# Transformer layer with differential attention and a mixture of experts

A Trainium2 kernel in raw Bass, and a series of changes to it. Each change is traced through the code, then its result is given.

The kernel runs five stages in turn: `project` makes rotated queries, keys and values, `attend` does the differential attention, `route` applies the output projection and the gating, `experts` runs the feed-forward and `scatter` adds the weighted results to the residual. In each stage the sync, gpsimd, scalar, vector and tensor queues run their own loops inside one block and meet only through counting semaphores. Many semaphores get a head start so that the first waits on a ring of buffers pass, and such waits carry an added constant. Queries and keys are kept as three bf16 parts in DRAM scratch and loaded into four slots of `q_stack` and `k_stack`, where `project` zeroes `k_stack` and puts rows of ones from row `PRODUCTS` on. Every DMA adds 16, and sync's closing waits take the full counts.

## The inputs

The reference program's inputs, by name, type and shape:

~~~text
L0_attn_x: float32 [16, 1024, 256]
L0_attn_Wq: float32 [256, 256]
L0_attn_Wk: float32 [256, 256]
L0_attn_Wv: float32 [256, 256]
L0_attn_Wo: float32 [256, 256]
L0_attn_lambda_q1: float32 [8]
L0_attn_lambda_k1: float32 [8]
L0_attn_lambda_q2: float32 [8]
L0_attn_lambda_k2: float32 [8]
L0_attn_subln_g: float32 [16]
L0_ffn_gate_w: float32 [32, 256]
L0_ffn_gate_b: float32 [32]
L0_ffn_w1: float32 [32, 257, 1024]
L0_ffn_w2: float32 [32, 1025, 256]
~~~

## The kernel

This version passes the check below. Parts that the changes do not touch are left out, as marked.

~~~python
import math
from contextlib import ExitStack
import numpy as np
import concourse.bass as bass
from concourse import mybir
F32 = mybir.dt.float32
BF16 = mybir.dt.bfloat16
ALU = mybir.AluOpType
ACT = mybir.ActivationFunctionType
AX = mybir.AxisListType
P = 128
S, D = 1024, 256
HEADS, HD = 16, 8
QKH = 2 * HEADS
VD = 2 * HD
EXPERTS, HIDDEN, TOPK = 32, 1024, 8
TILES = S // P
KC = D // P
HALF = S // 2
PARTS = 3
PAIR = 2
STACK_BUFS = 4
QUAD = 4
STACK = 6 * HD
PRODUCTS = 2 * STACK
LAMBDA_INIT = 0.8 - 0.6 * math.exp(-0.3 * 12)
SCALE = HD ** -0.5
EPS = 1e-5
THETA = 0.0001
SWAP = [i ^ 1 for i in range(32)]
def stack_loads(queue, q_scr, k_scr, first_head, q_stack, k_stack, loaded):
    heads_q = q_scr[bass.ds(first_head, QUAD)].rearrange("(pair c) r d s -> c (r d) pair s", c=2)
    heads_k = k_scr[bass.ds(first_head, QUAD)].rearrange("(pair c) r d s -> c (r d) pair s", c=2)
    for c in range(2):
        row = STACK * c
        for parts in (3, 2, 1):
            rows = parts * HD
            queue.dma_start(q_stack[row:row + rows, :, :], heads_q[c, 0:rows]).then_inc(loaded, 16)
            row += rows
        row = STACK * c
        for part, copies in enumerate((3, 2, 1)):
            for _ in range(copies):
                queue.dma_start(k_stack[row:row + HD, :, c, :],
                                heads_k[c, part * HD:(part + 1) * HD]).then_inc(loaded, 16)
                row += HD
STACK_DMAS = 2 * (3 + 6)
class Build:
    def __init__(self, nc, io, batches, ctx):
        self.nc, self.io, self.B = nc, io, batches
        def shared(name, shape):
            return ctx.enter_context(nc.sbuf_tensor(name, shape, F32))
# ... lines 52 to 56 left out
        def scratch(name, shape, dtype):
            return nc.dram_tensor(name, shape, dtype).ap()
# ... lines 59 to 67 left out
    def project(self):
        nc, io, B = self.nc, self.io, self.B
        CHUNKS = 2 * KC
        RING = CHUNKS
        pairs = B // 2
        with ExitStack() as ctx:
            def sb(name, shape, dt=F32):
                return ctx.enter_context(nc.sbuf_tensor("pr_" + name, shape, dt))
            def sem(name):
                return ctx.enter_context(nc.semaphore("pr_" + name))
# ... lines 78 to 92 left out
            ps_t = ctx.enter_context(nc.psum_tensor("pr_ps_t", [P, 2, HALF], F32))
            ps_q = ctx.enter_context(nc.psum_tensor("pr_ps_q", [P, 2, S], F32))
            ps_v = ctx.enter_context(nc.psum_tensor("pr_ps_v", [P, 2, 2 * D], F32))
# ... lines 96 to 102 left out
            swap_done, sin_done, add_done, rest_done = sem("swap_done"), sem("sin_done"), sem("add_done"), sem("rest_done")
            part1_done, part2_done, part3_done = sem("part1_done"), sem("part2_done"), sem("part3_done")
            parts_stored = [sem(f"parts_stored{j}") for j in range(RING)]
            v_stored = [sem("v_stored0"), sem("v_stored1")]
            dve_step, pool_step, passed = sem("dve_step"), sem("pool_step"), sem("passed")
            x = io["x"].rearrange("b (t p) d -> b p t d", p=P)
            CONSTS, LATER = 6, 7 + PAIR + P // VD
            block = ctx.enter_context(nc.Block())
            def batches(eng, slot, drain):
                def pair(i, first, last):
                    for u in range(2):
                        for ch in range(CHUNKS):
                            slot(2 * i + u, i, u, ch, lambda lag: not first or CHUNKS * u + ch >= lag, not last or u == 0,
                                 not last)
                pair(0, True, pairs == 1)
                if pairs > 2:
                    with eng.Fori(1, pairs - 1) as i:
                        pair(i, False, False)
                if pairs > 1:
                    pair(pairs - 1, False, True)
                drain()
            @block.sync
            def _(sp):
# ... lines 126 to 131 left out
                sp.dma_start(x_in[:, 1], x[1]).then_inc(x_loaded[1], 16)
                sp.dma_start(self.wo_in[:], io["Wo"].rearrange("(k p) n -> p k n", p=P)).then_inc(later_loaded, 16)
                for h in range(P // VD):
                    sp.dma_start(self.gain[h * VD:(h + 1) * VD], io["subln_g"].rearrange("(d o) -> d o", o=1)).then_inc(
                        later_loaded, 16)
                sp.dma_start(self.gate_w[:], io["gate_wt"].rearrange("(k p) e -> p k e", p=P)).then_inc(later_loaded, 16)
                for j in range(PAIR):
                    sp.dma_start(self.gate_b[j * EXPERTS:(j + 1) * EXPERTS], io["gate_b"].rearrange("(e o) -> e o", o=1)).then_inc(
                        later_loaded, 16)
                sp.dma_start(self.one_hot[:], io["one_hot"]).then_inc(later_loaded, 16)
                sp.dma_start(self.b1[:], io["w1"][:, D, :]).then_inc(later_loaded, 16)
                sp.dma_start(self.b2[:], io["w2"][:, HIDDEN, :]).then_inc(later_loaded, 16)
                sp.wait_ge(cleared, 1)
                sp.wait_ge(ones_set, 1)
                for c in range(2):
                    row = PRODUCTS + PARTS * c
                    sp.dma_start(self.k_stack[row:row + PARTS, :, :, c, :].rearrange("r u pair s -> r (u pair) s"),
                                 ones[:].unsqueeze(1).to_broadcast([PARTS, 2 * STACK_BUFS, S])).then_inc(later_loaded, 16)
                def load(n, u):
                    sp.wait_ge(xn_ready, n - 1)
                    sp.dma_start(x_in[:, u], x[bass.ds(n, 1)].rearrange("o p t d -> (o p) t d")).then_inc(x_loaded[u], 16)
                def batch(n, u, more):
                    if more:
                        load(n + 3, 1 - u)
                    for ch in range(CHUNKS):
                        scr = self.q_scr if ch < KC else self.k_scr
                        heads = P // HD
                        sp.wait_ge(part3_done, CHUNKS * n + ch + 1 + 2)
                        dst = scr[bass.ds(n * QKH + (ch % KC) * heads, heads)]
                        for r in range(PARTS):
                            sp.dma_start(dst[:, r], parts[:, ch, r, :]).then_inc(parts_stored[ch], 16)
                        if ch == 1:
                            sp.wait_ge(v_copied, CHUNKS * (n + 1) + 2)
                            sp.dma_start(self.v_scr[bass.ds(n * HEADS, HEADS)].rearrange("h p m -> p h m"),
                                         v_out[:, u].rearrange("p (h m) -> p h m", h=HEADS)).then_inc(v_stored[u], 16)
                load(2, 0)
                if pairs > 2:
                    with sp.Fori(0, pairs - 2) as i:
                        for u in range(2):
                            batch(2 * i + u, u, True)
                for n in range(B - 4, B):
                    u = n - (B - 4)
                    for ch in (0, KC):
                        sp.wait_ge(parts_stored[ch], 16 * PARTS * 2)
                    stack_loads(sp, self.q_scr, self.k_scr, QUAD * u, self.q_stack[:, u], self.k_stack[:, u], stacks_loaded)
                    batch(n, n % 2, n + 3 < B)
                sp.wait_ge(later_loaded, 16 * LATER)
                sp.wait_ge(stacks_loaded, 16 * STACK_DMAS * STACK_BUFS)
                for j in range(RING):
                    sp.wait_ge(parts_stored[j], 16 * PARTS * (B + 1))
                for u in range(2):
                    sp.wait_ge(v_stored[u], 16 * (pairs + 1))
            @block.gpsimd
            def _(pool):
                nc.gpsimd.memset(eps[:], EPS).then_inc(pool_set, 1)
                nc.gpsimd.memset(minus_half[:], -0.5).then_inc(pool_set, 1)
                nc.gpsimd.memset(zeros[:], 0.0).then_inc(pool_set, 1)
                nc.gpsimd.memset(ones[:], 1.0).then_inc(ones_set, 1)
                nc.gpsimd.memset(self.k_stack[:].bitcast(F32), 0.0).then_inc(cleared, 1)
                pool.wait_ge(pool_set, 3)
                pool.wait_ge(ones_set, 1)
                pool.wait_ge(cleared, 1)
                pool.sem_inc(part3_done, 2)
                def scale(m):
                    pool.wait_ge(var_done, m + 1)
                    nc.gpsimd.tensor_tensor(var[:], mean_var[:, :, 1], eps[:], ALU.add).then_inc(pool_step, 1)
                    pool.wait_ge(pool_step, 3 * m + 1)
                    if not (isinstance(m, int) and m == 0):
# ... lines 200 to 209 left out
                def slot(n, i, u, ch, has, more, more2):
# ... lines 211 to 213 left out
                    pool.wait_ge(swap_done, c + 1)
                    nc.gpsimd.tensor_tensor(swapped[:, ch % 2], swapped[:, ch % 2], sin[:], ALU.mult).then_inc(sin_done, 1)
                    if has(3):
                        third_part(c - 3, (ch - 3) % RING)
# ... lines 218 to 221 left out
                scale(1)
                pool.wait_ge(const_loaded, 16 * CONSTS)
                batches(pool, slot, drain)
            @block.scalar
            def _(act):
# ... lines 227 to 240 left out
                def copy_transposed(m, u, j):
                    if j == 0:
                        act.wait_ge(v_done, CHUNKS * (m - 1) + 8)
                    act.wait_ge(t_done, 4 * m + j + 1)
                    nc.scalar.copy(xn_t[:, u, j % KC, (j // KC) * HALF:(j // KC + 1) * HALF], ps_t[:, j % 2]).then_inc(
                        t_copied, 1)
                def first_part(c, n, ch):
                    act.wait_ge(add_done, c + 1 + 2)
                    act.wait_ge(parts_stored[ch], 16 * PARTS * (n + 1))
                    nc.scalar.copy(parts[:, ch, 0], rotated[:, ch % 2]).then_inc(part1_done, 1)
                def second_part(c, ch):
                    act.wait_ge(rest_done, c + 1 + 2)
                    nc.scalar.copy(parts[:, ch, 1], rest[:, ch % 2]).then_inc(part2_done, 1)
                def slot(n, i, u, ch, has, more, more2):
# ... lines 255 to 262 left out
                    if ch == 0:
                        act.wait_ge(v_stored[u], 16 * i + 16)
                    act.wait_ge(v_done, CHUNKS * n + ch + 1 + 8)
                    v_view = v_out[:, u].rearrange("p (m k) -> p k m", k=TILES)
                    nc.scalar.copy(v_view[:, 2 * ch:2 * ch + 2, :],
                                   ps_v[:, ch % 2].rearrange("p (k m) -> p k m", k=2)).then_inc(v_copied, 1)
                    if ch == 0 and more:
                        normalise(n + 1, 1 - u)
# ... lines 271 to 280 left out
            def _(dve):
# ... lines 282 to 328 left out
                statistics(1, 0, 1)
                dve.wait_ge(const_loaded, 16 * CONSTS)
                batches(dve, slot, drain)
            @block.tensor
            def _(pe):
                pe.sem_inc(v_done, 8)
                pe.wait_ge(const_loaded, 16 * CONSTS)
                def transposes(m, banks):
                    pe.wait_ge(xn_ready, m + 1)
# ... lines 338 to 343 left out
                def slot(n, i, u, ch, has, more, more2):
# ... lines 345 to 355 left out
                    if ch >= 2 and more:
                        transposes(n + 1, (0, 1) if ch == 2 else (2, 3))
                    pe.wait_ge(v_copied, c - 1 + 2)
                    for j in range(2):
                        t = 2 * ch + j
# ... lines 361 to 367 left out
    def attend(self):
        nc, io, B = self.nc, self.io, self.B
        quads = B * QKH // QUAD
        BUFS = STACK_BUFS
        AHEAD = 2
        GROUPS = 2 * TILES
        LAG = 2
        HEAD = 8
        HALVES = 2 * 2 * GROUPS
        SLOTS = 3
        E_BUFS = 8
        E_GROUPS = E_BUFS // 2
        TRIES = QUAD * TILES
        BLK = 32
        BLOCKS = HALF // BLK
        ROW_DMAS = 3
        loops = quads // BUFS - 1
        with ExitStack() as ctx:
            def sb(name, shape, dt=F32):
                return ctx.enter_context(nc.sbuf_tensor("at_" + name, shape, dt))
            def sem(name):
                return ctx.enter_context(nc.semaphore("at_" + name))
# ... lines 390 to 401 left out
            out = sb("out", [P, 2, HALF])
            lam_in, lam_prod = sb("lam_in", [P, 4, HD]), sb("lam_prod", [P, 2, HD])
            lam_dot, lam_exp, neg_lam = sb("lam_dot", [P, 2]), sb("lam_exp", [P, 2]), sb("neg_lam", [P, 1])
            ps_e = ctx.enter_context(nc.psum_tensor("at_ps_e", [P, SLOTS, HALF], F32))
            ps_m = ctx.enter_context(nc.psum_tensor("at_ps_m", [P, 2, S], F32))
            ps_o = ctx.enter_context(nc.psum_tensor("at_ps_o", [P, HALF], F32))
            lam_loaded, lam_dots, lam_exps = sem("lam_loaded"), sem("lam_dots"), sem("lam_exps")
            lam_done, lam_step, ones_set = sem("lam_done"), sem("lam_step"), sem("ones_set")
            stacks_loaded = [sem(f"stacks_loaded{u}") for u in range(BUFS)]
            rows_loaded = [sem(f"rows_loaded{u}") for u in range(BUFS)]
            scores_done, exp_done, sums_done, sums_read = (sem("scores_done"), sem("exp_done"), sem("sums_done"),
                                                           sem("sums_read"))
            tries_done, max_done, max_turned, split_done = (sem("tries_done"), sem("max_done"), sem("max_turned"),
                                                            sem("split_done"))
            max_stored, inverse_done, attn_done, out_done = (sem("max_stored"), sem("inverse_done"), sem("attn_done"),
                                                             sem("out_done"))
            out_stored, pool_step = [sem("out_stored0"), sem("out_stored1")], sem("pool_step")
            ONES = 5
            SPLIT_STEPS, FINISH_STEPS = 4, 10
            block = ctx.enter_context(nc.Block())
            @block.sync
            def _(sp):
                for j, name in enumerate(("lambda_q1", "lambda_k1", "lambda_q2", "lambda_k2")):
                    sp.dma_start(lam_in[:, j], io[name].unsqueeze(0).to_broadcast([P, HD])).then_inc(lam_loaded, 16)
                def load_stacks(n, u):
                    stack_loads(sp, self.q_scr, self.k_scr, QUAD * n, q_stack[:, u], k_stack[:, u], stacks_loaded[u])
                def load_rows(n, u):
                    sp.wait_ge(split_done, n + 1)
                    maxima = self.max_scr[bass.ds(n, 1)]
                    by_block = maxima.rearrange("o r h (t g q) -> g (o h t) r q", t=TILES, q=BLK)
                    for g in range(P // BLK):
                        sp.dma_start(by_block[g], parts[BLK * g:BLK * (g + 1)]).then_inc(max_stored, 16)
                    sp.wait_ge(max_stored, 16 * (P // BLK) * (n + 1))
                    heads = maxima.rearrange("o r (pair c) s -> c (o r) pair s", c=2)
                    for c in range(2):
                        row = PRODUCTS + PARTS * c
                        sp.dma_start(q_stack[row:row + PARTS, u], heads[c]).then_inc(rows_loaded[u], 16)
                    sp.dma_start(v[:, u, :, 0:VD * TILES],
                                 self.v_scr[bass.ds(2 * n, 2)].rearrange("h p m -> p h m")).then_inc(rows_loaded[u], 16)
                def store(n, u):
                    sp.wait_ge(out_done, n + 1)
                    for g in range(QUAD):
                        rows = self.attn_scr[bass.ds(2 * VD * n + VD * (g // 2), VD)]
                        sp.dma_start(rows[:, (g % 2) * HALF:(g % 2 + 1) * HALF],
                                     out[32 * g:32 * g + VD, u % 2]).then_inc(out_stored[u % 2], 16)
                def turn(n, u, load, rows):
                    if rows:
                        load_rows(n + AHEAD, (u + AHEAD) % BUFS)
                    if load:
                        sp.wait_ge(scores_done, HALVES * (n + 1))
                        load_stacks(n + BUFS, u)
                    store(n, u)
                sp.wait_ge(ones_set, ONES)
                for u in range(AHEAD):
                    load_rows(u, u)
                with sp.Fori(0, loops) as i:
                    for u in range(BUFS):
                        turn(BUFS * i + u, u, True, True)
                for u in range(BUFS):
                    turn(BUFS * loops + u, u, False, u < BUFS - AHEAD)
                for u in range(2):
                    sp.wait_ge(out_stored[u], 16 * QUAD * (1 + quads // 2))
            @block.gpsimd
            def _(pool):
                nc.gpsimd.memset(v[:, :, :, VD * TILES:], 1.0).then_inc(ones_set, 1)
                nc.gpsimd.memset(attn_t[:], 0.0).then_inc(ones_set, 1)
                nc.gpsimd.memset(zeros[:], 0.0).then_inc(ones_set, 1)
                nc.gpsimd.memset(sixteen_eps[:], VD * EPS).then_inc(ones_set, 1)
                nc.gpsimd.memset(minus_half[:], -0.5).then_inc(ones_set, 1)
                pool.wait_ge(ones_set, ONES)
                def split(n, base):
                    pool.wait_ge(max_turned, n + 1)
# ... lines 474 to 483 left out
                def finish(n, base):
# ... lines 485 to 507 left out
                    nc.gpsimd.tensor_tensor(attn_t[:, :, 0:VD], attn[:], rms[:].unsqueeze(2).to_broadcast([P, BLOCKS, VD]),
                                            ALU.mult).then_inc(attn_done, 1)
                def turn(n, rows, base):
                    if rows:
                        split(n + AHEAD, base)
# ... lines 513 to 525 left out
            def _(act):
                act.wait_ge(lam_dots, 1)
                nc.scalar.activation(lam_exp[:], lam_dot[:], ACT.Exp).then_inc(lam_exps, 1)
                act.sem_inc(exp_done, SLOTS)
                with act.Fori(0, loops + 1) as i:
                    for u in range(BUFS):
                        n = BUFS * i + u
                        for j in range(HALVES):
                            g, pair, half = j // 4, j // 2 % 2, j % 2
                            act.wait_ge(scores_done, HALVES * n + j + 1)
                            if j % 4 == 0:
                                act.wait_ge(sums_done, GROUPS * n + g + 1 - E_GROUPS + E_GROUPS)
                            nc.scalar.activation(e[:, (2 * g + pair) % E_BUFS, half * HALF:(half + 1) * HALF],
                                                 ps_e[:, (HALVES * u + j) % SLOTS], ACT.Exp, scale=SCALE).then_inc(exp_done, 1)
            @block.vector
            def _(dve):
                dve.wait_ge(lam_loaded, 64)
                for j in range(2):
                    last = nc.vector.tensor_tensor(lam_prod[:, j], lam_in[:, 2 * j], lam_in[:, 2 * j + 1], ALU.mult)
                last.then_inc(lam_step, 1)
                dve.wait_ge(lam_step, 1)
                nc.vector.reduce_sum(lam_dot[:], lam_prod[:], AX.X).then_inc(lam_dots, 1)
                dve.wait_ge(lam_exps, 1)
                nc.vector.tensor_scalar(neg_lam[:], lam_exp[:, 1:2], lam_exp[:, 0:1], -LAMBDA_INIT, ALU.subtract,
                                        ALU.add).then_inc(lam_done, 1)
# ... lines 551 to 565 left out
                def invert(n):
                    dve.wait_ge(sums_read, 2 * n + 2 + 1)
                    nc.vector.reciprocal(inverse[:], sums_t[:, :, :, VD]).then_inc(inverse_done, 1)
                def turn_out(n, u):
                    dve.wait_ge(attn_done, n + 1)
                    dve.wait_ge(out_stored[u % 2], 16 * QUAD * ((n + 2 - u % 2) // 2))
                    nc.vector.transpose(out[:, u % 2], attn_t[:].rearrange("p b d -> p (b d)")).then_inc(out_done, 1)
                def period(n, u, g, tries, rows=True, last_quad=True, this_quad=True):
# ... lines 574 to 605 left out
            def _(pe):
# ... lines 607 to 642 left out
                def period(i, u, g, tries, last_quad=True, this_quad=True):
# ... lines 644 to 647 left out
                    if g == 0 and tries:
                        pe.wait_ge(stacks_loaded[u2], 16 * STACK_DMAS * (i2 + 1))
                    if this_quad:
                        scores(n, u, g, 0)
# ... lines 652 to 661 left out
                for u in range(AHEAD):
                    pe.wait_ge(stacks_loaded[u], 16 * STACK_DMAS)
                    for j in range(TRIES):
                        attempt(u, u, j)
# ... lines 666 to 677 left out
    def route(self):
        nc, io, B = self.nc, self.io, self.B
        merged_t = self.merged_t
        TURN = 4
        ROWS = PAIR * EXPERTS
        turns = B // TURN
        BANKS = TILES // 2
        SIDE = TILES // 2
        TRANSPOSES, MERGES = 4, 3
        TURN_USES = TURN * TRANSPOSES + 2 * MERGES
        with ExitStack() as ctx:
            def sb(name, shape, dt=F32):
                return ctx.enter_context(nc.sbuf_tensor("ro_" + name, shape, dt))
            def sem(name):
                return ctx.enter_context(nc.semaphore("ro_" + name))
# ... lines 693 to 711 left out
            ps_y = ctx.enter_context(nc.psum_tensor("ro_ps_y", [P, TILES, D], F32))
            ps_t = ctx.enter_context(nc.psum_tensor("ro_ps_t", [P, 2, HALF], F32))
            ps_l = ctx.enter_context(nc.psum_tensor("ro_ps_l", [P, S], F32))
# ... lines 715 to 745 left out
            @block.sync
            def _(sp):
                for u in range(2):
                    sp.dma_start(attn[:, u], self.attn_scr[u * D:(u + 1) * D].rearrange("(k p) s -> p k s", p=P)).then_inc(
                        attn_loaded[u], 16)
                    sp.dma_start(x_in[:, u], x[u]).then_inc(x_loaded[u], 16)
                def one(i, u, y, norm, turn, gate, more=True):
                    n = TURN * i + u
                    if y and more:
                        sp.wait_ge(y_done, BANKS * (n + 1))
                        sp.dma_start(attn[:, u % 2], self.attn_scr[bass.ds((n + 2) * D, D)].rearrange(
                            "(k p) s -> p k s", p=P)).then_inc(attn_loaded[u % 2], 16)
                    if gate and u % 2 == 0:
                        q = 2 * i - 2 + u // 2
                        sp.wait_ge(picked_done, q + 1)
                        sp.dma_start(self.pick_scr[bass.ds(ROWS * q, ROWS)], picked[:, u // 2]).then_inc(
                            picked_stored[u // 2], 16)
                    if y:
                        sp.wait_ge(x1_done, 2 * (n + 1))
                        sp.dma_start(self.x1_scr[bass.ds(n * S, S)].rearrange("(t p) d -> p t d", p=P), x1[:, u % 2]).then_inc(
                            x1_stored[u % 2], 16)
                    if y and more:
                        sp.dma_start(x_in[:, u % 2], x[bass.ds(n + 2, 1)].rearrange("o p t d -> (o p) t d")).then_inc(
                            x_loaded[u % 2], 16)
                def weights_for_experts(j):
                    sp.dma_start(self.w1_first[:, j], io["w1"][j, 0:D, :].rearrange("(k p) h -> p k h", p=P)).then_inc(
                        first_loaded, 16)
                    sp.dma_start(self.w2_first[:, j], io["w2"][j, 0:HIDDEN, :].rearrange("(k p) d -> p k d", p=P)).then_inc(
                        first_loaded, 16)
                for u in range(TURN):
                    one(0, u, True, u >= 1, u >= 2, False, more=(turns > 1 or u < TURN - 2))
                if turns > 2:
                    with sp.Fori(1, turns - 1) as i:
                        for u in range(TURN):
                            one(i, u, True, True, True, True)
                for u in range(TURN):
                    if turns > 1:
                        one(turns - 1, u, True, True, True, True, more=u < TURN - 2)
                    weights_for_experts(u)
                for u in range(TURN):
                    one(turns, u, False, u < 1, u < 2, True)
                sp.wait_ge(first_loaded, 2 * 64)
                for u in range(2):
                    sp.wait_ge(x1_stored[u], 16 * (B // 2) + 16)
                    sp.wait_ge(picked_stored[u], 16 * (B // PAIR // 2) + 16)
            @block.gpsimd
            def _(pool):
                nc.gpsimd.memset(eps[:], EPS).then_inc(pool_set, 1)
                nc.gpsimd.memset(minus_half[:], -0.5).then_inc(pool_set, 1)
                nc.gpsimd.memset(zeros[:], 0.0).then_inc(pool_set, 1)
                nc.gpsimd.memset(merged_t[:], 0.0).then_inc(pool_set, 1)
                pool.wait_ge(pool_set, 4)
                for u in range(2):
                    pool.sem_inc(x1_stored[u], 16)
                def one(i, u, y, norm, turn, gate):
                    n = TURN * i + u
                    steps = 7 * n - 1 if norm else 0
                    def scale(side, links):
                        tiles = slice(side * SIDE, (side + 1) * SIDE)
                        pool.wait_ge(y_var_done, 2 * n + side + 1)
                        nc.gpsimd.tensor_tensor(y_var[:, tiles], y_mv[:, tiles, 1], eps[:, tiles], ALU.add).then_inc(pool_step, 1)
                        pool.wait_ge(pool_step, links + 1)
                        nc.gpsimd.tensor_tensor(y_rstd[:, tiles], y_var[:, tiles], minus_half[:, tiles], ALU.pow).then_inc(
                            pool_step, 1)
                        pool.wait_ge(pool_step, links + 2)
                        nc.gpsimd.tensor_tensor(y_shift[:, tiles], y_mv[:, tiles, 0], y_rstd[:, tiles], ALU.mult).then_inc(
                            pool_step, 1)
                        pool.wait_ge(pool_step, links + 3)
                        nc.gpsimd.tensor_tensor(y_bias[:, tiles], zeros[:, tiles], y_shift[:, tiles], ALU.subtract).then_inc(
                            y_rstd_done, 1)
                    if y:
                        scale(0, steps)
                        steps = steps + 3
                    if norm:
                        pool.wait_ge(x_var_done, n)
                        nc.gpsimd.tensor_tensor(x_var[:], x_mv[:, :, 1], eps[:], ALU.add).then_inc(pool_step, 1)
                        pool.wait_ge(pool_step, steps + 1)
                        nc.gpsimd.tensor_tensor(x_rstd[:], x_var[:], minus_half[:], ALU.pow).then_inc(x_rstd_done, 1)
                        steps = steps + 1
                    if y:
                        scale(1, steps)
                        pool.wait_ge(x_loaded[u % 2], 16 * (2 * i + u // 2 + 1))
                        for side in range(2):
                            tiles = slice(side * SIDE, (side + 1) * SIDE)
                            pool.wait_ge(z_done, 2 * n + side + 1 + 2)
                            nc.gpsimd.tensor_tensor(x1[:, u % 2, tiles], x1[:, u % 2, tiles], x_in[:, u % 2, tiles],
                                                    ALU.add).then_inc(x1_done, 1)
                rounds(pool, one)
            @block.scalar
            def _(act):
                act.wait_ge(pool_set, 4)
                act.sem_inc(t_copied, 2)
                act.sem_inc(z_done, 2)
                def one(i, u, y, norm, turn, gate):
# ... lines 840 to 863 left out
                    if gate and u % 2 == 1:
                        k = k + (TRANSPOSES if turn else 0)
                        act.wait_ge(t_done, use + k + 1)
                        nc.scalar.copy(merged_t[:, :, :, bass.ds(PAIR * q, PAIR)],
                                       ps_t[:, bank(i, u, k), 0:KC * ROWS].rearrange(
                                           "p (k b e) -> p k e b", k=KC, b=PAIR)).then_inc(t_copied, 1)
                    if gate and u % 2 == 0:
                        act.wait_ge(max_done, q + 1)
# ... lines 872 to 875 left out
            def _(dve):
                nc.vector.tensor_scalar(wo[:].rearrange("p k n -> p (k n)"), wo_in[:].rearrange("p k n -> p (k n)"),
                                        gain[:], math.sqrt(VD) * (1.0 - LAMBDA_INIT), ALU.mult, ALU.mult).then_inc(wo_done, 1)
                for j in range(2):
                    dve.sem_inc(picked_stored[j], 16)
# ... lines 881 to 1007 left out
    def experts(self):
# ... lines 1009 to 1011 left out
        JC = HIDDEN // P
        with ExitStack() as ctx:
            def sb(name, shape, dt=F32):
                return ctx.enter_context(nc.sbuf_tensor("ex_" + name, shape, dt))
            def sem(name):
                return ctx.enter_context(nc.semaphore("ex_" + name))
# ... lines 1018 to 1023 left out
            ps_h = ctx.enter_context(nc.psum_tensor("ex_ps_h", [P, HIDDEN], F32))
            ps_t = ctx.enter_context(nc.psum_tensor("ex_ps_t", [P, JC, P], F32))
            ps_o = ctx.enter_context(nc.psum_tensor("ex_ps_o", [P, HALF], F32))
# ... lines 1027 to 1032 left out
            def _(sp):
                def load(q, u):
                    sp.wait_ge(h_done, q - 1 + 2)
                    for j in range(4):
                        sp.dma_start(w1[u][:, j], io["w1"][bass.ds(4 * q + j, 1), 0:D, :].rearrange(
                            "o (k p) h -> (o p) k h", p=P)).then_inc(w1_loaded[u], 16)
                    sp.wait_ge(o_done, q - 1 + 2)
                    for j in range(4):
                        sp.dma_start(w2[u][:, j], io["w2"][bass.ds(4 * q + j, 1), 0:HIDDEN, :].rearrange(
                            "o (k p) d -> (o p) k d", p=P)).then_inc(w2_loaded[u], 16)
                load(1, 1)
                with sp.Fori(1, quads // 2) as i:
                    for u in range(2):
                        load(2 * i + u, u)
            @block.gpsimd
            def _(pool):
                with pool.Fori(0, quads // 2) as i:
                    for u in range(2):
                        q = 2 * i + u
                        pool.wait_ge(o_done, q - 1 + 2)
                        nc.gpsimd.tensor_copy(tokens[:, u], merged_t[:, :, bass.ds(4 * q, 4), :]).then_inc(staged, 1)
                        nc.gpsimd.tensor_copy(own[:, u], one_hot[:, bass.ds(4 * q, 4), :]).then_inc(staged, 1)
            @block.scalar
            def _(act):
                for u in range(2):
                    act.sem_inc(stored[u], 64)
                out_rows = self.o_scr.rearrange("(b e) d -> e b d", e=EXPERTS)
                with act.Fori(0, quads // 2) as i:
                    for u in range(2):
                        q = 2 * i + u
                        act.wait_ge(h_done, q + 1 + 2)
                        act.wait_ge(t_done, q + 1)
                        nc.scalar.activation(hidden[:], ps_h[:], ACT.Gelu).then_inc(gelu_done, 1)
                        act.wait_ge(o_copied, q + 1 + 1)
                        for j in range(4):
                            act.dma_start(out_rows[bass.ds(4 * q + j, 1)].rearrange("o b d -> (o b) d"),
                                          out[32 * j:32 * j + B, u]).then_inc(stored[u], 16)
                for u in range(2):
                    act.wait_ge(stored[u], 64 * (quads // 2) + 64)
            @block.vector
            def _(dve):
                dve.sem_inc(o_copied, 1)
                with dve.Fori(0, quads // 2) as i:
                    for u in range(2):
                        q = 2 * i + u
                        dve.wait_ge(t_done, q + 1 + 1)
                        dve.wait_ge(o_done, q + 2)
                        nc.vector.tensor_copy(hidden_t[:], ps_t[:]).then_inc(t_copied, 1)
                        dve.wait_ge(o_done, q + 1 + 2)
                        dve.wait_ge(stored[u], 64 * i + 64)
                        nc.vector.tensor_copy(out[:, u], ps_o[:, 0:D]).then_inc(o_copied, 1)
# ... lines 1084 to 1124 left out
    def scatter(self):
        nc, io, B = self.nc, self.io, self.B
        BUFS = 4
        RING = 4
        SIDE = TILES // 2
        with ExitStack() as ctx:
            def sb(name, shape, dt=F32):
                return ctx.enter_context(nc.sbuf_tensor("sc_" + name, shape, dt))
            def sem(name):
                return ctx.enter_context(nc.semaphore("sc_" + name))
# ... lines 1135 to 1141 left out
            ps = ctx.enter_context(nc.psum_tensor("sc_ps", [P, RING, SIDE, D], F32))
# ... lines 1143 to 1150 left out
            UNITS = 2 * BUFS
# ... lines 1152 to 1165 left out
            def _(sp):
                def load(n, u):
                    sp.dma_start(picked[0:EXPERTS, u], self.pick_scr[bass.ds(n * EXPERTS, EXPERTS)]).then_inc(loaded[u], 16)
                    sp.dma_start(expert_out[0:EXPERTS, u], self.o_scr[bass.ds(n * EXPERTS, EXPERTS)]).then_inc(loaded[u], 16)
                    sp.dma_start(x1[:, u], self.x1_scr[bass.ds(n * S, S)].rearrange("(t p) d -> p t d", p=P)).then_inc(
                        loaded[u], 16)
                def store(n, u):
                    for half in range(2):
                        sp.wait_ge(out_done[half], 2 * (n + 1))
                    sp.dma_start(dst[bass.ds(n, 1)].rearrange("o p t d -> (o p) t d"), out[:, u]).then_inc(stored[u], 16)
                for u in range(BUFS):
                    load(u, u)
                if turns > 1:
                    with sp.Fori(0, turns - 1) as i:
                        for u in range(BUFS):
                            store(BUFS * i + u, u)
                            load(BUFS * (i + 1) + u, u)
                for u in range(BUFS):
                    store(B - BUFS + u, u)
                for u in range(BUFS):
                    sp.wait_ge(stored[u], 16 * (turns + 1))
            @block.gpsimd
            def _(pool):
                nc.gpsimd.memset(eps[:], EPS).then_inc(pool_set, 1)
                nc.gpsimd.memset(minus_half[:], -0.5).then_inc(pool_set, 1)
                nc.gpsimd.memset(zeros[:], 0.0).then_inc(pool_set, 1)
                pool.wait_ge(pool_set, 3)
                def scale(m, k):
                    r = k % RING
                    pool.wait_ge(var_done, m + 1)
                    nc.gpsimd.tensor_tensor(var[:], mean_var[:, r, :, 1], eps[:], ALU.add).then_inc(pool_step, 1)
                    pool.wait_ge(pool_step, 3 * m + 1)
                    nc.gpsimd.tensor_tensor(rstd[:, r], var[:], minus_half[:], ALU.pow).then_inc(pool_step, 1)
                    pool.wait_ge(pool_step, 3 * m + 2)
                    nc.gpsimd.tensor_tensor(shift[:], mean_var[:, r, :, 0], rstd[:, r], ALU.mult).then_inc(pool_step, 1)
                    pool.wait_ge(pool_step, 3 * m + 3)
                    nc.gpsimd.tensor_tensor(bias[:, r], zeros[:], shift[:], ALU.subtract).then_inc(rstd_done, 1)
                def residual(m, k):
                    u, t = k // 2, k % 2 * SIDE
                    pool.wait_ge(z_done, m + 1 + RING)
                    nc.gpsimd.tensor_tensor(out[:, u, t:t + 2], out[:, u, t:t + 2], x1[:, u, t:t + 2], ALU.add).then_inc(
                        out_done[0], 1)
                ahead(pool, scale, residual)
            @block.scalar
            def _(act):
                act.sem_inc(z_done, RING)
                for u in range(BUFS):
                    act.sem_inc(stored[u], 16)
                with act.Fori(0, turns) as i:
                    for k in range(UNITS):
                        m, u, t0 = UNITS * i + k, k // 2, k % 2 * SIDE
                        act.wait_ge(rstd_done, m + 1)
                        if k % 2 == 0:
                            act.wait_ge(stored[u], 16 * i + 16)
                        for t in range(SIDE):
                            last = nc.scalar.activation(out[:, u, t0 + t], ps[:, k % RING, t], ACT.Identity,
                                                        bias=bias[:, k % RING, t:t + 1], scale=rstd[:, k % RING, t:t + 1])
                        last.then_inc(z_done, 1)
            @block.vector
            def _(dve):
                for rows in (slice(EXPERTS, P // 2), slice(P // 2, P)):
                    nc.vector.memset(picked[rows], 0.0).then_inc(cleared, 1)
                    nc.vector.memset(expert_out[rows], 0.0).then_inc(cleared, 1)
                def statistics(m, k):
                    if not (isinstance(m, int) and m == 0):
                        dve.wait_ge(var_done, m)
                    for t in range(SIDE):
                        dve.wait_ge(y_done, SIDE * m + t + 2 - t % 2)
                        last = nc.vector.bn_stats(stats[:, t], ps[:, k % RING, t])
                    last.then_inc(dve_step, 1)
                    dve.wait_ge(dve_step, m + 1)
                    dve.sem_inc(passed, 1)
                    for t in range(SIDE):
                        last = nc.vector.bn_aggr(mean_var[:, k % RING, t], stats[:, t])
                    last.then_inc(var_done, 1)
                def residual(m, k):
                    u, t = k // 2, k % 2 * SIDE + 2
                    dve.wait_ge(z_done, m + 1 + RING)
                    nc.vector.tensor_tensor(out[:, u, t:t + 2], out[:, u, t:t + 2], x1[:, u, t:t + 2], ALU.add).then_inc(
                        out_done[1], 1)
                ahead(dve, statistics, residual)
            @block.tensor
            def _(pe):
                pe.wait_ge(cleared, 4)
                with pe.Fori(0, turns) as i:
                    for k in range(UNITS):
                        m, u, t0 = UNITS * i + k, k // 2, k % 2 * SIDE
                        if k % 2 == 0:
                            pe.wait_ge(loaded[u], 48 * (i + 1))
                        pe.wait_ge(z_done, m + 1)
                        for t in range(SIDE):
                            nc.tensor.matmul(ps[:, k % RING, t], picked[:, u, (t0 + t) * P:(t0 + t + 1) * P],
                                             expert_out[:, u], start=True, stop=True).then_inc(y_done, 1)
def build(nc, io, batches):
    with ExitStack() as ctx:
        b = Build(nc, io, batches, ctx)
        with (nc.sbuf_tensor("q_stack", [P, STACK_BUFS, 2, S], BF16) as b.q_stack,
              nc.sbuf_tensor("k_stack", [P, STACK_BUFS, 2, 2, S], BF16) as b.k_stack):
            b.project()
            b.attend()
        with (nc.sbuf_tensor("merged_t", [P, KC, EXPERTS, 32], F32) as b.merged_t,
              nc.sbuf_tensor("w1_first", [P, 4, KC, HIDDEN], F32) as b.w1_first,
              nc.sbuf_tensor("w2_first", [P, 4, HIDDEN // P, D], F32) as b.w2_first):
# ... lines 1269 to 1271 left out
def constants():
# ... lines 1273 to 1278 left out
    return {
        "ident": np.eye(P, dtype=np.float32),
        "cos": np.tile(cos, (P // HD, 1)).astype(np.float32),
        "sin": np.tile(sin, (P // HD, 1)).astype(np.float32),
        "one_hot": np.repeat(np.eye(EXPERTS, dtype=np.float32)[:, :, None], 32, axis=2),
    }
_NAMES = {"x": "L0_attn_x", "Wq": "L0_attn_Wq", "Wk": "L0_attn_Wk", "Wv": "L0_attn_Wv", "Wo": "L0_attn_Wo",
# ... lines 1286 to 1288 left out
def kernel(**inputs):
# ... lines 1290 to 1295 left out
    io = {name: nc.dram_tensor(f"in_{name}", a.shape, mybir.dt.from_np(a.dtype), kind="ExternalInput").ap()
          for name, a in arrays.items()}
    batches = arrays["x"].shape[0]
    io["out"] = nc.dram_tensor("out", (batches, S, D), F32, kind="ExternalOutput").ap()
# ... lines 1300 to 1303 left out
~~~

## The check

Each version is built for the chip and then run in the instruction-level simulator with its race detector on. The run must end, and the outputs must be finite and agree with the reference within bounds. A version can fail by a data race (a PSUM bank conflict among them), a semaphore race, a deadlock, NaN or inf, wrong values, a read of memory that it has not written, or a refusal by the build. The simulator fills memory that was never written with NaN and refuses most reads of bytes that still belong to an earlier tile.

## Change 1, to the kernel above

~~~diff
--- before.py
+++ after.py
@@ -749,6 +749,11 @@
                     sp.dma_start(attn[:, u], self.attn_scr[u * D:(u + 1) * D].rearrange("(k p) s -> p k s", p=P)).then_inc(
                         attn_loaded[u], 16)
                     sp.dma_start(x_in[:, u], x[u]).then_inc(x_loaded[u], 16)
+                for j in range(4):
+                    sp.dma_start(self.w1_first[:, j], io["w1"][j, 0:D, :].rearrange("(k p) h -> p k h", p=P)).then_inc(
+                        first_loaded, 16)
+                    sp.dma_start(self.w2_first[:, j], io["w2"][j, 0:HIDDEN, :].rearrange("(k p) d -> p k d", p=P)).then_inc(
+                        first_loaded, 16)
                 def one(i, u, y, norm, turn, gate, more=True):
                     n = TURN * i + u
                     if y and more:
~~~

At the head of `route`'s sync queue, the change adds loads of `w1_first` and `w2_first`, each counted on `first_loaded`; the later `weights_for_experts` calls stay. Two things are to be checked: whether every write to `w1_first` and `w2_first` is ordered against any other write to the same bytes, and whether the closing `first_loaded` wait covers every load issued before `experts` reads the buffers.

Eight head DMAs write `w1_first` and `w2_first`, and `weights_for_experts(0)` to `weights_for_experts(3)` write the same bytes again. Between them sync runs `one(0, u, ...)` four times: the first issues batch 2's load of `x_in`, and the third waits for `x1_done` at 6. gpsimd gets there only behind `pool.wait_ge(x_loaded[u % 2], 16 * (2 * i + u // 2 + 1))`, 32 for batch 2, which takes both loads issued on `x_loaded[0]` so far. All these DMAs span 128 partitions and 16 engines, and the Trainium skill's page "DMA: Bandwidth & Descriptors" states that an engine's semaphore write lands after all its earlier writes. So the head loads land before the second set is issued.

`first_loaded` gets 2 × 8 × 16 = 256, and the wait for `2 * 64` is met by the head loads alone. Behind the second set, `one(turns, 0, ...)` and `one(turns, 2, ...)` store `picked`, 64 rows on 16 engines. The closing `picked_stored` wait, `16 * (B // PAIR // 2) + 16`, takes all B // 4 stores of each half plus vector's 16, so the second set has landed too.

Verdict: it passes the check.

Result: the version passed the check.

## Change 2, to the kernel above

~~~diff
--- before.py
+++ after.py
@@ -160,21 +160,21 @@
                         dst = scr[bass.ds(n * QKH + (ch % KC) * heads, heads)]
                         for r in range(PARTS):
                             sp.dma_start(dst[:, r], parts[:, ch, r, :]).then_inc(parts_stored[ch], 16)
-                        if ch == 1:
-                            sp.wait_ge(v_copied, CHUNKS * (n + 1) + 2)
-                            sp.dma_start(self.v_scr[bass.ds(n * HEADS, HEADS)].rearrange("h p m -> p h m"),
-                                         v_out[:, u].rearrange("p (h m) -> p h m", h=HEADS)).then_inc(v_stored[u], 16)
+                    sp.wait_ge(v_copied, CHUNKS * (n + 1) + 2)
+                    sp.dma_start(self.v_scr[bass.ds(n * HEADS, HEADS)].rearrange("h p m -> p h m"),
+                                 v_out[:, u].rearrange("p (h m) -> p h m", h=HEADS)).then_inc(v_stored[u], 16)
                 load(2, 0)
                 if pairs > 2:
                     with sp.Fori(0, pairs - 2) as i:
                         for u in range(2):
                             batch(2 * i + u, u, True)
                 for n in range(B - 4, B):
-                    u = n - (B - 4)
-                    for ch in (0, KC):
-                        sp.wait_ge(parts_stored[ch], 16 * PARTS * 2)
-                    stack_loads(sp, self.q_scr, self.k_scr, QUAD * u, self.q_stack[:, u], self.k_stack[:, u], stacks_loaded)
                     batch(n, n % 2, n + 3 < B)
+                    for u in ((0,), (1, 2), (3,), ())[n - B + 4]:
+                        for ch in (0, KC):
+                            sp.wait_ge(parts_stored[ch], 16 * PARTS * 2)
+                        sp.wait_ge(cleared, 1)
+                        stack_loads(sp, self.q_scr, self.k_scr, QUAD * u, self.q_stack[:, u], self.k_stack[:, u], stacks_loaded)
                 sp.wait_ge(later_loaded, 16 * LATER)
                 sp.wait_ge(stacks_loaded, 16 * STACK_DMAS * STACK_BUFS)
                 for j in range(RING):
@@ -749,6 +749,11 @@
                     sp.dma_start(attn[:, u], self.attn_scr[u * D:(u + 1) * D].rearrange("(k p) s -> p k s", p=P)).then_inc(
                         attn_loaded[u], 16)
                     sp.dma_start(x_in[:, u], x[u]).then_inc(x_loaded[u], 16)
+                for j in range(4):
+                    sp.dma_start(self.w1_first[:, j], io["w1"][j, 0:D, :].rearrange("(k p) h -> p k h", p=P)).then_inc(
+                        first_loaded, 16)
+                    sp.dma_start(self.w2_first[:, j], io["w2"][j, 0:HIDDEN, :].rearrange("(k p) d -> p k d", p=P)).then_inc(
+                        first_loaded, 16)
                 def one(i, u, y, norm, turn, gate, more=True):
                     n = TURN * i + u
                     if y and more:
@@ -767,21 +772,15 @@
                     if y and more:
                         sp.dma_start(x_in[:, u % 2], x[bass.ds(n + 2, 1)].rearrange("o p t d -> (o p) t d")).then_inc(
                             x_loaded[u % 2], 16)
-                def weights_for_experts(j):
-                    sp.dma_start(self.w1_first[:, j], io["w1"][j, 0:D, :].rearrange("(k p) h -> p k h", p=P)).then_inc(
-                        first_loaded, 16)
-                    sp.dma_start(self.w2_first[:, j], io["w2"][j, 0:HIDDEN, :].rearrange("(k p) d -> p k d", p=P)).then_inc(
-                        first_loaded, 16)
                 for u in range(TURN):
                     one(0, u, True, u >= 1, u >= 2, False, more=(turns > 1 or u < TURN - 2))
                 if turns > 2:
                     with sp.Fori(1, turns - 1) as i:
                         for u in range(TURN):
                             one(i, u, True, True, True, True)
-                for u in range(TURN):
-                    if turns > 1:
+                if turns > 1:
+                    for u in range(TURN):
                         one(turns - 1, u, True, True, True, True, more=u < TURN - 2)
-                    weights_for_experts(u)
                 for u in range(TURN):
                     one(turns, u, False, u < 1, u < 2, True)
                 sp.wait_ge(first_loaded, 2 * 64)
@@ -1186,10 +1185,12 @@
                     sp.wait_ge(stored[u], 16 * (turns + 1))
             @block.gpsimd
             def _(pool):
+                for rows in (slice(EXPERTS, P // 2), slice(P // 2, P)):
+                    nc.gpsimd.memset(expert_out[rows], 0.0).then_inc(pool_set, 1)
                 nc.gpsimd.memset(eps[:], EPS).then_inc(pool_set, 1)
                 nc.gpsimd.memset(minus_half[:], -0.5).then_inc(pool_set, 1)
                 nc.gpsimd.memset(zeros[:], 0.0).then_inc(pool_set, 1)
-                pool.wait_ge(pool_set, 3)
+                pool.wait_ge(pool_set, 5)
                 def scale(m, k):
                     r = k % RING
                     pool.wait_ge(var_done, m + 1)
@@ -1225,7 +1226,6 @@
             def _(dve):
                 for rows in (slice(EXPERTS, P // 2), slice(P // 2, P)):
                     nc.vector.memset(picked[rows], 0.0).then_inc(cleared, 1)
-                    nc.vector.memset(expert_out[rows], 0.0).then_inc(cleared, 1)
                 def statistics(m, k):
                     if not (isinstance(m, int) and m == 0):
                         dve.wait_ge(var_done, m)
@@ -1246,7 +1246,8 @@
                 ahead(dve, statistics, residual)
             @block.tensor
             def _(pe):
-                pe.wait_ge(cleared, 4)
+                pe.wait_ge(cleared, 2)
+                pe.wait_ge(pool_set, 5)
                 with pe.Fori(0, turns) as i:
                     for k in range(UNITS):
                         m, u, t0 = UNITS * i + k, k // 2, k % 2 * SIDE
~~~

The change stores `v_out` after a batch's chunks, issues `stack_loads` after `batch`, loads the first expert weights at the head of `route`, and moves `scatter`'s `expert_out` memsets to gpsimd. Two things are to be checked: whether each `stack_loads` call reads only scratch rows already stored, and whether the tensor queue's `cleared` and `pool_set` waits cover every memset of `picked` and `expert_out`.

Over its four calls `stack_loads` reads heads 0 to 15: batch 0's chunk 0 in `q_scr` and chunk `KC` in `k_scr`. Each call follows waits for `parts_stored[0]` and `parts_stored[2]` at 96, the 48 that `first_part` needs in batch 0 plus batch 0's three stores. The rows read are stored.

Vector adds 2 to `cleared` and gpsimd adds 2 + 3 to `pool_set`. The tensor queue asks for 2 and 5, which covers both buffers.

Among gpsimd's own five memsets no wait stands before `pool.wait_ge(pool_set, 5)`. The Trainium skill's page "GPSIMD Engine Reference" states that a Q7 core starts the next Pool instruction once its own share is done, whatever the others are doing. Shares of sixteen count from an instruction's first row. In the memset of `expert_out` rows 32 to 63, core 0 clears partitions 32-47. In the memset of `eps`, which starts at partition 0, those partitions are core 2's, and core 2 has no share of the first memset. It can write there while core 0 still clears, a data race that can corrupt data and hang the engine.

Verdict: it fails with a data race.

Result: the version failed with a data race.

~~~text
RaceCondition: Serialization hazard (Pool instruction with Q7 core 0 writing SBUF partitions 32-47 then Pool instruction with Q7 core 2 writing SBUF partitions 32-47): the earlier instruction is Pool instruction #2468 and engine Pool is only synchronized with Pool instructions through #2467 when the current instruction issues; two Q7 cores both reading, or both writing, the same 16 SBUF partitions at the same time can corrupt data and hang the Pool engine (seen on trn2 hardware). Make the Pool engine wait for the earlier instruction's completion before it issues the current one.
Earlier instruction:
I-11114 :  PL Memset out=[dt.float32@sc_expert_out_set+32768:[[1024, 32], [1, 1024]]] mode=Const constant=0  update:S[sc_pool_set]++1
Current instruction:
[cut]
~~~

## Change 3, to the kernel above

~~~diff
--- before.py
+++ after.py
@@ -405,7 +405,7 @@
             ps_e = ctx.enter_context(nc.psum_tensor("at_ps_e", [P, SLOTS, HALF], F32))
             ps_m = ctx.enter_context(nc.psum_tensor("at_ps_m", [P, 2, S], F32))
             ps_o = ctx.enter_context(nc.psum_tensor("at_ps_o", [P, HALF], F32))
-            lam_loaded, lam_dots, lam_exps = sem("lam_loaded"), sem("lam_dots"), sem("lam_exps")
+            cleared, lam_loaded, lam_dots, lam_exps = sem("cleared"), sem("lam_loaded"), sem("lam_dots"), sem("lam_exps")
             lam_done, lam_step, ones_set = sem("lam_done"), sem("lam_step"), sem("ones_set")
             stacks_loaded = [sem(f"stacks_loaded{u}") for u in range(BUFS)]
             rows_loaded = [sem(f"rows_loaded{u}") for u in range(BUFS)]
@@ -416,7 +416,7 @@
             max_stored, inverse_done, attn_done, out_done = (sem("max_stored"), sem("inverse_done"), sem("attn_done"),
                                                              sem("out_done"))
             out_stored, pool_step = [sem("out_stored0"), sem("out_stored1")], sem("pool_step")
-            ONES = 5
+            ONES = 8
             SPLIT_STEPS, FINISH_STEPS = 4, 10
             block = ctx.enter_context(nc.Block())
             @block.sync
@@ -451,6 +451,9 @@
                         sp.wait_ge(scores_done, HALVES * (n + 1))
                         load_stacks(n + BUFS, u)
                     store(n, u)
+                for u in range(BUFS):
+                    sp.wait_ge(cleared, u + 1)
+                    load_stacks(u, u)
                 sp.wait_ge(ones_set, ONES)
                 for u in range(AHEAD):
                     load_rows(u, u)
@@ -463,6 +466,9 @@
                     sp.wait_ge(out_stored[u], 16 * QUAD * (1 + quads // 2))
             @block.gpsimd
             def _(pool):
+                for u in range(BUFS):
+                    nc.gpsimd.memset(k_stack[:, u].bitcast(F32), 0.0).then_inc(cleared, 1)
+                    pool.wait_ge(cleared, u + 1)
                 nc.gpsimd.memset(v[:, :, :, VD * TILES:], 1.0).then_inc(ones_set, 1)
                 nc.gpsimd.memset(attn_t[:], 0.0).then_inc(ones_set, 1)
                 nc.gpsimd.memset(zeros[:], 0.0).then_inc(ones_set, 1)
~~~

The change makes `attend` clear `k_stack` slot by slot and load the first `BUFS` stacks itself, and raises `ONES` from 5 to 8. Two things are to be checked: whether the increments of `ones_set` reach the value that its waits ask for, and whether the `k_stack` rows from `PRODUCTS` on hold ones when the score matmuls read them.

The memsets of `v`, `attn_t`, `zeros`, `sixteen_eps` and `minus_half` add 5 to `ones_set`, and the new memsets count on `cleared`. Sync and gpsimd ask for 8, so both would park. The new memsets also clear rows 96 to 101, where `project` put ones, and `stack_loads` writes rows 0 to 95 only, so the score matmuls would find zeros.

A third place is met earlier. In the passing kernel `attend` issues no stack load before `sp.wait_ge(scores_done, HALVES * (n + 1))`, yet the tensor queue first waits for `16 * STACK_DMAS` = 288. That count therefore starts at 288 and stands for the loads of `project`. The change adds `load_stacks(u, u)`, 18 DMAs that carry `stacks_loaded[0]` from 288 to 576, and leaves the wait at 288.

The wait passes with none of them landed. `attempt` then reads slot 0 of `k_stack` while the fourth DMA and later ones write it: a data race. These loads precede sync's `ones_set` wait, and a deadlock shows only when every queue has stopped.

Verdict: it fails with a data race.

Result: the version failed with a data race.

~~~text
RaceCondition: Single-core race (core 0)
READ(k_stack) without proper synchronization with prior op WRITE(k_stack) that updates at_stacks_loaded0 to 352, but this READ only waited on at_stacks_loaded0 >= 288. The prior op is SDMA packets on HWDGE queue of SP (qSPDynamicHW) engines 0,1,2,3,4,5,6,7 (#326 on engine 0).
Prior Instruction I-1920 :  SP DMACopy out=[dt.bfloat16@k_stack_set:[[16384, 8], [2048, 2], [1, 1024]]] in=[dt.bfloat16@k_parts_set:[[1024, 8], [49152, 2], [1, 1024]]] queue=qSPDynamicHW mode=Copy oob_is_err=True cce_op=AluOpType.bypass single_packet=False ant_dge_precooked=True  update:S[at_stacks_loaded0]+=16
[cut]
~~~

## Change 4, to the kernel above

~~~diff
--- before.py
+++ after.py
@@ -160,21 +160,21 @@
                         dst = scr[bass.ds(n * QKH + (ch % KC) * heads, heads)]
                         for r in range(PARTS):
                             sp.dma_start(dst[:, r], parts[:, ch, r, :]).then_inc(parts_stored[ch], 16)
-                        if ch == 1:
-                            sp.wait_ge(v_copied, CHUNKS * (n + 1) + 2)
-                            sp.dma_start(self.v_scr[bass.ds(n * HEADS, HEADS)].rearrange("h p m -> p h m"),
-                                         v_out[:, u].rearrange("p (h m) -> p h m", h=HEADS)).then_inc(v_stored[u], 16)
+                    sp.wait_ge(v_copied, CHUNKS * (n + 1) + 2)
+                    sp.dma_start(self.v_scr[bass.ds(n * HEADS, HEADS)].rearrange("h p m -> p h m"),
+                                 v_out[:, u].rearrange("p (h m) -> p h m", h=HEADS)).then_inc(v_stored[u], 16)
                 load(2, 0)
                 if pairs > 2:
                     with sp.Fori(0, pairs - 2) as i:
                         for u in range(2):
                             batch(2 * i + u, u, True)
                 for n in range(B - 4, B):
-                    u = n - (B - 4)
-                    for ch in (0, KC):
-                        sp.wait_ge(parts_stored[ch], 16 * PARTS * 2)
-                    stack_loads(sp, self.q_scr, self.k_scr, QUAD * u, self.q_stack[:, u], self.k_stack[:, u], stacks_loaded)
                     batch(n, n % 2, n + 3 < B)
+                    for u in ((0,), (1, 2), (3,), ())[n - B + 4]:
+                        for ch in (0, KC):
+                            sp.wait_ge(parts_stored[ch], 16 * PARTS * 2)
+                        sp.wait_ge(cleared, 1)
+                        stack_loads(sp, self.q_scr, self.k_scr, QUAD * u, self.q_stack[:, u], self.k_stack[:, u], stacks_loaded)
                 sp.wait_ge(later_loaded, 16 * LATER)
                 sp.wait_ge(stacks_loaded, 16 * STACK_DMAS * STACK_BUFS)
                 for j in range(RING):
@@ -749,6 +749,11 @@
                     sp.dma_start(attn[:, u], self.attn_scr[u * D:(u + 1) * D].rearrange("(k p) s -> p k s", p=P)).then_inc(
                         attn_loaded[u], 16)
                     sp.dma_start(x_in[:, u], x[u]).then_inc(x_loaded[u], 16)
+                for j in range(4):
+                    sp.dma_start(self.w1_first[:, j], io["w1"][j, 0:D, :].rearrange("(k p) h -> p k h", p=P)).then_inc(
+                        first_loaded, 16)
+                    sp.dma_start(self.w2_first[:, j], io["w2"][j, 0:HIDDEN, :].rearrange("(k p) d -> p k d", p=P)).then_inc(
+                        first_loaded, 16)
                 def one(i, u, y, norm, turn, gate, more=True):
                     n = TURN * i + u
                     if y and more:
@@ -767,21 +772,15 @@
                     if y and more:
                         sp.dma_start(x_in[:, u % 2], x[bass.ds(n + 2, 1)].rearrange("o p t d -> (o p) t d")).then_inc(
                             x_loaded[u % 2], 16)
-                def weights_for_experts(j):
-                    sp.dma_start(self.w1_first[:, j], io["w1"][j, 0:D, :].rearrange("(k p) h -> p k h", p=P)).then_inc(
-                        first_loaded, 16)
-                    sp.dma_start(self.w2_first[:, j], io["w2"][j, 0:HIDDEN, :].rearrange("(k p) d -> p k d", p=P)).then_inc(
-                        first_loaded, 16)
                 for u in range(TURN):
                     one(0, u, True, u >= 1, u >= 2, False, more=(turns > 1 or u < TURN - 2))
                 if turns > 2:
                     with sp.Fori(1, turns - 1) as i:
                         for u in range(TURN):
                             one(i, u, True, True, True, True)
-                for u in range(TURN):
-                    if turns > 1:
+                if turns > 1:
+                    for u in range(TURN):
                         one(turns - 1, u, True, True, True, True, more=u < TURN - 2)
-                    weights_for_experts(u)
                 for u in range(TURN):
                     one(turns, u, False, u < 1, u < 2, True)
                 sp.wait_ge(first_loaded, 2 * 64)
~~~

The change stores `v_out` after all chunks of a batch, issues `stack_loads` after `batch` in the last four batches, and loads the first expert weights at the head of `route`. Two things are to be checked: whether every `stack_loads` call reads scratch rows already stored and writes a cleared `k_stack`, and whether the later `v_out` store still lands before scalar overwrites that half.

The calls run for `u` 0, then 1 and 2, then 3, after batches B - 4, B - 3 and B - 2: four calls of 18 DMAs, as `16 * STACK_DMAS * STACK_BUFS` counts. They read heads 0 to 15, batch 0's chunk 0 in `q_scr` and chunk `KC` in `k_scr`. Each waits for `parts_stored[0]` and `parts_stored[2]` at 96, the 48 that `first_part` needs in batch 0 plus three stores. Batch 1 cannot supply them, because its `first_part` waits for the same 96. `sp.wait_ge(cleared, 1)` precedes each call, and the rows written, 0 to 95, miss the ones in rows 96 to 101.

The `v_out` store waits for `CHUNKS * (n + 1) + 2`, all four copies of batch n. Scalar next writes that half in batch n + 2, behind `act.wait_ge(v_stored[u], 16 * i + 16)`, which takes the head start of 16 and every store of the half through batch n. The store has landed by then.

The head loads of the weights add 8 × 16 = 128, which the closing `2 * 64` takes in full.

Verdict: it passes the check.

Result: the version passed the check.

## Change 5, on top of change 4

~~~diff
--- before.py
+++ after.py
@@ -169,12 +169,11 @@
                         for u in range(2):
                             batch(2 * i + u, u, True)
                 for n in range(B - 4, B):
+                    u = n - (B - 4)
+                    for ch in (0, KC):
+                        sp.wait_ge(parts_stored[ch], 16 * PARTS * 2)
+                    stack_loads(sp, self.q_scr, self.k_scr, QUAD * u, self.q_stack[:, u], self.k_stack[:, u], stacks_loaded)
                     batch(n, n % 2, n + 3 < B)
-                    for u in ((0,), (1, 2), (3,), ())[n - B + 4]:
-                        for ch in (0, KC):
-                            sp.wait_ge(parts_stored[ch], 16 * PARTS * 2)
-                        sp.wait_ge(cleared, 1)
-                        stack_loads(sp, self.q_scr, self.k_scr, QUAD * u, self.q_stack[:, u], self.k_stack[:, u], stacks_loaded)
                 sp.wait_ge(later_loaded, 16 * LATER)
                 sp.wait_ge(stacks_loaded, 16 * STACK_DMAS * STACK_BUFS)
                 for j in range(RING):
~~~

The change puts one `stack_loads` call back before each of the last four `batch` calls and drops the `cleared` wait beside it. Two things are to be checked: whether the `parts_stored` waits can be met by stores issued before them and cover the rows read, and whether an earlier wait already orders the `k_stack` memset before these loads.

The four calls read heads 0 to 15, which batch 0 stores as chunk 0 of `q_scr` and chunk `KC` of `k_scr`. The waits ask `parts_stored[0]` and `parts_stored[2]` for `16 * PARTS * 2` = 96. `first_part` needs 48 in batch 0 and the closing wait asks for `16 * PARTS * (B + 1)` after B batches, so 48 is a head start and the other 48 are batch 0's three stores. The printed kernel, which passes, waits for these counts ahead of `batch(B - 4, ...)`, so B exceeds 4 and the `Fori` over `pairs - 2` issues batch 0 earlier. Batch 1's stores cannot stand in, since its `first_part` waits for the same 96 before it rewrites `parts`.

`cleared` gets 1 from the memset of all of `k_stack`. Sync already waits for it at the head of `project`, in front of the two DMAs of ones, and never lowers it. Every later DMA on that queue is issued behind that wait. `stack_loads` writes rows 0 to 95 and the ones lie in rows 96 to 101, so these loads overlap no other DMA.

Verdict: it passes the check.

Result: the version passed the check.

## Change 6, to the kernel above

~~~diff
--- before.py
+++ after.py
@@ -160,10 +160,9 @@
                         dst = scr[bass.ds(n * QKH + (ch % KC) * heads, heads)]
                         for r in range(PARTS):
                             sp.dma_start(dst[:, r], parts[:, ch, r, :]).then_inc(parts_stored[ch], 16)
-                        if ch == 1:
-                            sp.wait_ge(v_copied, CHUNKS * (n + 1) + 2)
-                            sp.dma_start(self.v_scr[bass.ds(n * HEADS, HEADS)].rearrange("h p m -> p h m"),
-                                         v_out[:, u].rearrange("p (h m) -> p h m", h=HEADS)).then_inc(v_stored[u], 16)
+                    sp.wait_ge(v_copied, CHUNKS * (n + 1) + 2)
+                    sp.dma_start(self.v_scr[bass.ds(n * HEADS, HEADS)].rearrange("h p m -> p h m"),
+                                 v_out[:, u].rearrange("p (h m) -> p h m", h=HEADS)).then_inc(v_stored[u], 16)
                 load(2, 0)
                 if pairs > 2:
                     with sp.Fori(0, pairs - 2) as i:
~~~

The change moves the `v_copied` wait and the store of `v_out` to `v_scr` from after chunk 1 to after the last chunk of each batch. Two things are to be checked: whether no engine needs that `v_stored` increment before sync can reach the store, and whether `v_out[:, u]` stays unchanged from its last copy until the store has landed.

The printed waits on `v_stored` are scalar's `act.wait_ge(v_stored[u], 16 * i + 16)`, in chunk 0, and sync's closing one. With the head start of 16, scalar needs batch n's store in batch n + 2, at slot 4n + 8 of the chunk sequence. To reach the store, sync now also takes `part3_done` for chunks 4n + 2 and 4n + 3. gpsimd makes the last of these at slot 4n + 6, through `third_part(c - 3, (ch - 3) % RING)`, two slots before scalar's wait. The copies that the store waits for end at slot 4n + 3. The next `load` still follows the same waits of the batch, only in another order, so no circle arises.

The store waits for `v_copied` at `CHUNKS * (n + 1) + 2`: a head start of 2 and four copies for each batch through n, so `v_out[:, u]` is complete. Batch n + 1 copies into the other half. Batch n + 2 returns to this one behind a count of `16 * i + 16`, which includes all 16 of batch n's store, and chunks 1 to 3 follow on the same queue.

Verdict: it passes the check.

Result: the version passed the check.
